# A change to a kernel

A Trainium2 kernel in raw Bass. Each change is traced through the code before it is run; then its result is given, and at the end why.

## The inputs

From the reference program:

~~~python
kernel_name = 'mk_seq_postln_d1_jaxref_r4_12b041'
~~~

The reference program's inputs, by name, type and shape:

~~~text
L0_attn_x: float32 [4, 1024, 512]
L0_attn_Wq: float32 [512, 512]
L0_attn_Wk: float32 [512, 32]
L0_attn_Wv: float32 [512, 32]
L0_attn_Wo: float32 [512, 512]
L0_attn_bo: float32 [512]
L0_ffn_gate_w: float32 [512, 1536]
L0_ffn_up_w: float32 [512, 1536]
L0_ffn_down_w: float32 [1536, 512]
L0_ffn_gate_scale: float32 [1536]
L0_ffn_up_scale: float32 [1536]
L0_ffn_down_scale: float32 [512]
~~~

## The kernel

This version passes the check below. Parts that the changes do not touch are left out, as marked.

~~~python
from contextlib import ExitStack
import numpy as np
import concourse.bass as bass
from concourse import mybir
F32 = mybir.dt.float32
F32R = mybir.dt.float32r
BF16 = mybir.dt.bfloat16
F16 = mybir.dt.float16
I32 = mybir.dt.int32
U8 = mybir.dt.uint8
ALU = mybir.AluOpType
ACT = mybir.ActivationFunctionType
AX_X = mybir.AxisListType.X
P = 128
D = 512
H = 16
HD = 32
ROPE = HD // 2
DC = D // P
I = 1536
IC = I // P
TILES = 2
T = TILES * P
HQ = 4
NQ = H // HQ
SCALE = HD ** -0.5
WEIGHT_SCALE = (1.0, 1.0, SCALE, 1.0)
EPS = 1e-5
NEG = -1e30
X_SCALE = 2.0 ** 11
ROW = HD + ROPE + 1
QE = HD // 4
PARTS = 3
P_SCALE = 2.0 ** 15
EXP_BITS = 0x7F800000
ROUND = 1.5 * 2.0 ** 20
ROUND_MIN = ROUND * 2.0 ** -6
OVER = float(np.float32(np.finfo(np.float32).max / 464))
OVER_BACK = float(np.float32(1.0 / np.float64(OVER)))
HID = 3
CHUNKS = 3 * IC
RING = 7
MAGICS = 3
FIRST = {
    "tensor": """
        XT.0:0 XT.1:0 Q.0:0 KV:0 KT:0 Q.1:0 XT.0:1 XT.1:1 S.0.0:0 S.0.1:0 KV:1 S.0.2:0 S.0.3:0 PT.0.0:0 S.1.0:0
        S.1.1:0 PT.0.1:0 PT.0.2:0 S.1.2:0 PT.0.3:0 S.1.3:0 PV.0:0 Q.0:1 WO.0:0 PT.1.0:0 Q.1:1 PT.1.1:0 PT.1.2:0
        PT.1.3:0 PV.1:0 WO.1:0 X1T.0:0 KT:1 X1T.1:0 S.0.0:1 G.0:0 XT.0:2 U.0:0 G.1:0 S.0.1:1 U.1:0 G.2:0 S.0.2:1 U.2:0
        G.3:0 S.0.3:1 XT.1:2 PT.0.0:1 U.3:0 S.1.0:1 DN.0:0 KV:2 S.1.1:1 G.4:0 U.4:0 G.5:0 PT.0.1:1 DN.1:0 S.1.2:1
        DN.2:0 U.5:0 PT.0.2:1 S.1.3:1 G.6:0 U.6:0 PT.0.3:1 Q.0:2 Q.1:2 PV.0:1 G.7:0 KT:2 DN.3:0
    """,
    "scalar": """
        XT.0:0 SW.2:0 W.0:0 W.1:0 XT.1:0 W.2:0 KV:0 QH.0:0 W.3:0 KH:0 W.4:0 W.5:0 XT.0:1 QH.1:0 W.6:0 KT:0 W.7:0 W.8:0
        W.9:0 W.10:0 XT.1:1 W.11:0 W.12:0 SW.3:0 S.0.0:0 W.13:0 S.0.1:0 E.0.0:0 E.0.1:0 S.0.2:0 W.14:0 S.0.3:0 W.15:0
        E.0.2:0 S.1.0:0 PT.0.0:0 W.16:0 E.0.3:0 W.17:0 PT.0.1:0 S.1.1:0 E.1.0:0 PT.0.2:0 S.1.2:0 KH:1 W.18:0 PT.0.3:0
        W.19:0 S.1.3:0 W.20:0 E.1.1:0 O2.0:0 W.21:0 W.22:0 E.1.2:0 W.23:0 PT.1.0:0 E.1.3:0 W.24:0 PT.1.1:0 QH.0:1
        PT.1.2:0 QH.1:1 PT.1.3:0 W.25:0 KV:1 W.26:0 W.27:0 O2.1:0 W.28:0 X1T.0:0 KT:1 W.29:0 X1T.1:0 S.0.0:1 XT.0:2
        A1.0:0 S.0.1:1 A1.1:0 E.0.0:1 S.0.2:1 B.0:0 E.0.1:1 S.0.3:1 XT.1:2 A1.2:0 B.1:0 PT.0.0:1 S.1.0:1 E.0.2:1
        A1.3:0 B.2:0 S.1.1:1 E.0.3:1 A1.4:0 B.3:0 W.30:0 PT.0.1:1 S.1.2:1 E.1.0:1 PT.0.2:1 S.1.3:1 W.31:0 E.1.1:1
        PT.0.3:1 A1.5:0 A1.6:0 B.4:0 W.32:0 KH:2 E.1.2:1 QH.1:2 QH.0:2 O2.0:1 W.33:0 E.1.3:1 W.34:0 W.35:0 PT.1.0:1
        B.5:0 A1.7:0 KT:2 PT.1.1:1 B.6:0 A1.8:0 PT.1.2:1 B.7:0
# ... lines 62 to 76 left out
    """,
    "gpsimd": """
        W.0:0 QA:0 W.1:0 QH:0 W.2:0 W.3:0 W.4:0 KV:0 W.5:0 W.6:0 W.7:0 W.8:0 W.9:0 W.10:0 W.11:0 W.12:0 W.13:0 N.0.0:0
        W.14:0 N.0.1:0 W.15:0 W.16:0 N.0.2:0 W.17:0 N.0.3:0 XB:0 W.18:0 W.19:0 W.20:0 N.1.0:0 W.21:0 N.1.1:0 QA:1
# ... lines 81 to 91 left out
RAMP = 3
ORDER = {
# ... lines 94 to 122 left out
def steps_of(text):
    steps = []
    for word in text.split():
        name, at = word.split(":")
        name, *args = name.split(".")
        steps.append((int(at), (name, *map(int, args))))
    return steps
def order_of(engine):
    return steps_of(ORDER[engine])
ONCE = ("C", "L", "W", "WE", "WA", "SW")
AGES = 1 + max(age for engine in ORDER for age, _ in order_of(engine))
def layer_kernel(nc, x, wq, wk, wv, wo, bo, gate_w, up_w, down_w, gate_s, up_s, down_s, rows, ident_d, seen_d, out):
    TOKENS = x.shape[0]
    GROUPS = TOKENS // T
    assert TOKENS % T == 0 and GROUPS >= AGES and x.shape[1] == D
    with ExitStack() as ctx:
        def sb(name, shape, dt=F32):
            return ctx.enter_context(nc.sbuf_tensor(name, shape, dt))
        pair = ctx.enter_context(nc.psum_tensor("pair", [P, 2, 512], F32))
        turned = ctx.enter_context(nc.psum_tensor("turned", [P, 2, 512], F32))
        bank_a, bank_b, bank_c, bank_d = pair[:, 0, :], pair[:, 1, :], turned[:, 0, :], turned[:, 1, :]
        gu = ctx.enter_context(nc.psum_tensor("gu", [P, 2, 2, T], F32))
        down = ctx.enter_context(nc.psum_tensor("down", [P, TILES, D], F32))
        wq_hi, wq_lo = sb("wq_hi", [P, DC, D], F32R), sb("wq_lo", [P, DC, D], F32R)
        wkv = sb("wkv", [P, DC, 2, 2 * HD], F32R)
        wkv_hi, wkv_lo = wkv[:, :, 0, :], wkv[:, :, 1, :]
        wo_hi, wo_lo = sb("wo_hi", [P, HQ, D], F32R), sb("wo_lo", [P, HQ, D], F32R)
        gate_q, up_q = sb("gate_q", [P, IC, DC, P], BF16), sb("up_q", [P, IC, DC, P], BF16)
        down_q = sb("down_q", [P, IC, D], F32R)
        ident = sb("ident", [P, P])
        seen_k = sb("seen_k", [P, P])
        seen_h = sb("seen_h", [P, P], F16)
        seen_q = sb("seen_q", [P, P], U8)
        bias_o = sb("bias_o", [P, D])
        scale_d = sb("scale_d", [P, D])
        scale_gu = sb("scale_gu", [P, 2 * IC])
        half_g = sb("half_g", [P, IC])
        half_gu = sb("half_gu", [P, IC])
        minus_half = sb("minus_half", [P, 1])
        eps = sb("eps", [P, 1])
        round_min = sb("round_min", [P, 1])
        stage, magic = sb("stage", [P, RING, 512]), sb("magic", [P, MAGICS, 512])
        mlp_tmp = sb("mlp_tmp", [P, 6 * T + TILES * D])
        tanh_t = mlp_tmp[:, 0:2 * T].rearrange("p (b n) -> p b n", b=2)
        silu_t = mlp_tmp[:, 2 * T:4 * T].rearrange("p (b n) -> p b n", b=2)
        hid_t = mlp_tmp[:, 4 * T:6 * T].rearrange("p (b n) -> p b n", b=2)
        down_t = mlp_tmp[:, 6 * T:6 * T + TILES * D].rearrange("p (a n) -> p a n", a=TILES)
        xin = sb("xin", [P, TILES, D])
        pos = sb("pos", [P, 2, TILES, ROW])
        x1 = sb("x1", [P, 2, TILES, D])
        mask_in = x1[:, 1, 0, 0:P]
        scale_in = x1[0:2 * IC, 1, 1, 0:P]
        xt_hi, xt_lo = sb("xt_hi", [P, DC, T], F32R), sb("xt_lo", [P, DC, T], F32R)
        x1t_hi, x1t_lo = sb("x1t_hi", [P, DC, T], F16), sb("x1t_lo", [P, DC, T], F16)
        turn = sb("turn", [P, 3, T])
        q_cos, q_sin = sb("q_cos", [P, 2, T]), sb("q_sin", [P, 2, T])
        q_parts = sb("q_parts", [P, 2, 4, T], F32R)
        q_stack = sb("q_stack", [P, TILES, H, P], F32R)
        q_bounce = nc.dram_tensor("q_bounce", [2, TILES, 4, QE, H, P], F32, kind="Internal").ap()
        k_part = sb("k_part", [P, TILES, 4, HD])
# ... lines 183 to 200 left out
        def signal(name, per=1):
            return ctx.enter_context(nc.semaphore(name)), per
        def wait(eng, sig, g, k):
            sem, per = sig
            reg, off = g
            at = off * per + k
            if reg is not None:
                assert at > 0
                eng.wait_ge(sem, reg * (2 * per) + at)
            elif at > 0:
                eng.wait_ge(sem, at)
        passed = ctx.enter_context(nc.semaphore("passed"))
        def hold(eng):
            eng.sem_inc(passed, 1)
        x_in = signal("x_in", 48)
        r_in = signal("r_in", 16)
        w_in = [signal(f"w_in_{n}") for n in ("k", "v", "q", "o")]
        ident_in = signal("ident_in")
        scale_gu_in = signal("scale_gu_in")
        seen_in = signal("seen_in")
        c_in = signal("c_in")
        chunk_in = [signal(f"chunk_in{s}") for s in range(RING)]
        y_out = [signal(f"y_out{parity}") for parity in range(2)]
        zeroed = signal("zeroed")
        w_hi = signal("w_hi")
        w_lo = signal("w_lo")
        seen_done = signal("seen_done")
        scales_t = signal("scales_t")
        scales_c = signal("scales_c")
        expo_done = signal("expo_done")
        magic_a, magic_done = signal("magic_a"), signal("magic_done")
        added = signal("added")
        taken = signal("taken")
        quantised = signal("quantised")
        xt_full = signal("xt_full", 2)
        kv_full = signal("kv_full")
        q_full = signal("q_full", 2)
        kt_full = signal("kt_full")
        s_full = signal("s_full", 8)
        pt_full = signal("pt_full", 8)
        pv_done = signal("pv_done", 2)
        wo_full = signal("wo_full", 2)
        x1t_full = signal("x1t_full", 2)
        xt_hi_done = signal("xt_hi_done", 2)
        xt_split = signal("xt_split", 2)
        xb_done = signal("xb_done")
        v_hi_done = signal("v_hi_done")
        k_hi_done = signal("k_hi_done")
        k_rotated = signal("k_rotated")
        kv_read = signal("kv_read")
        k_split = signal("k_split")
# ... lines 252 to 296 left out
        def run(eng, name, step):
            order = order_of(name)
            def peeled(n):
                for age, s in order:
                    if 0 <= n - age < GROUPS:
                        step(s, (None, n - age))
            for group, s in steps_of(FIRST[name]):
                step(s, (None, group))
            for n in range(RAMP, GROUPS + AGES - 1):
                peeled(n)
        def chunk_src(k):
            i, kind = divmod(k, 3)
            if kind == 2:
                return down_w[i * P:(i + 1) * P, :]
            w = (gate_w, up_w)[kind]
            return w.rearrange("(c p) n -> p c n", p=P)[:, :, i * P:(i + 1) * P]
        def chunk_dst(k):
            i, kind = divmod(k, 3)
            return down_q[:, i, :] if kind == 2 else (gate_q, up_q)[kind][:, i, :, :].rearrange("p c n -> p (c n)")
# ... lines 316 to 319 left out
        def query_part(w, c):
            return w[:, c, :].rearrange("p (d h) -> p d h", h=H)
# ... lines 322 to 326 left out
        def _(sp):
# ... lines 328 to 345 left out
            def load_rest(g):
                reg, off = g
                if reg is not None:
                    sp.wait_ge(y_out[off % 2][0], reg * 16 + off // 2 * 16)
                elif off >= 2:
                    sp.wait_ge(y_out[off % 2][0], off // 2 * 16)
                wait(sp, xb_done, g, 0)
                if off == 1 and reg is None:
                    sp.wait_ge(seen_done[0], 2)
                    sp.wait_ge(scales_t[0], 1)
                hold(sp)
                first = off * TILES if reg is None else reg * (2 * TILES) + off * TILES
                sp.dma_start(x1[:, off % 2, :, :], x_t[:, bass.ds(first, TILES), :]).then_inc(r_in[0], 16)
            def park_q(g, half):
                if half == 0:
                    wait(sp, q_rot_hi, g, 1)
                    hold(sp)
                    wait(sp, q_rot_split, g, 1)
                else:
                    wait(sp, q_rest_hi, g, 1)
                    hold(sp)
                    wait(sp, q_rest_split, g, 1)
                hold(sp)
                wait(sp, stacked[0], g, 0)
                hold(sp)
                wait(sp, stacked[1], g, 0)
                hold(sp)
                for v in range(2):
                    for a in range(TILES):
                        sp.dma_start(q_bounce[v, a, 2 * half:2 * half + 2].rearrange("c e h n -> (e h) c n"),
                                     q_parts[:, v, 2 * half:2 * half + 2, a * P:(a + 1) * P].bitcast(F32)).then_inc(parked[a][0], 16)
            def stack_q(g):
                wait(sp, s_full, g, 0)
                hold(sp)
                for a in range(TILES):
                    wait(sp, parked[a], g, 64)
                    hold(sp)
                    for u in range(4):
                        sp.dma_start(q_stack[u * HD:(u + 1) * HD, a, :, :].bitcast(F32),
                                     q_bounce[u % 2, a].rearrange("c e h n -> (c e) h n")).then_inc(stacked[a][0], 16)
            def load_chunk(k):
                if k >= RING:
                    sp.wait_ge(quantised[0], k - RING + 1)
                dst = stage[:, k % RING, :]
                sp.dma_start(dst if k % 3 == 2 else dst.rearrange("p (c n) -> p c n", c=DC),
                             chunk_src(k)).then_inc(chunk_in[k % RING][0], 16)
            def step(s, g):
                if s[0] == "ST":
                    store_y(g)
                elif s[0] == "C":
                    load_chunk(*s[1:])
                elif s[0] == "L":
                    load_weights(*s[1:])
                elif s[0] == "LR":
                    load_rest(g)
                elif s[0] == "QP":
                    park_q(g, *s[1:])
                elif s[0] == "QS":
                    stack_q(g)
                elif g[0] is not None or g[1] > 0:
                    load_x(g)
            sp.dma_start(ident[:], ident_d[:, 0:P]).then_inc(ident_in[0], 16)
            load_x((None, 0))
            sp.dma_start(seen_k[:], seen_d[0]).then_inc(seen_in[0], 16)
            sp.dma_start(mask_in, seen_d[1]).then_inc(seen_in[0], 16)
# ... lines 411 to 414 left out
            def load_weights(n):
                if n == 2:
                    sp.dma_start(wq_stage, wq.rearrange("(c p) n -> p c n", p=P)).then_inc(w_in[n][0], 16)
                elif n == 3:
                    for r in range(NQ):
                        sp.dma_start(wo_stage[r * HD:(r + 1) * HD, :, :],
                                     wo[r * P:(r + 1) * P, :].rearrange("(c d) n -> d c n", d=HD)).then_inc(w_in[n][0], 16)
                else:
                    sp.dma_start(bias_o[:], bo.partition_broadcast(P)).then_inc(c_in[0], 16)
                    sp.dma_start(scale_d[:], down_s.partition_broadcast(P)).then_inc(c_in[0], 16)
            def store_y(g):
                reg, off = g
                wait(sp, y_done, g, 2)
                hold(sp)
                first = off * TILES if reg is None else reg * (2 * TILES) + off * TILES
                sp.dma_start(out_t[:, bass.ds(first, TILES), :], x1[:, off % 2, :, :]).then_inc(y_out[off % 2][0], 16)
# ... lines 431 to 434 left out
        def _(pe):
            def split_product(bank, lhs_hi, lhs_lo, rhs_hi, rhs_lo, n):
                for c in range(n):
                    nc.tensor.matmul(bank, lhs_hi(c), rhs_hi(c), start=(c == 0), stop=False)
                    nc.tensor.matmul(bank, lhs_hi(c), rhs_lo(c), start=False, stop=False)
                    last = nc.tensor.matmul(bank, lhs_lo(c), rhs_hi(c), start=False, stop=(c == n - 1))
                return last
            def step(s, g):
# ... lines 443 to 559 left out
                elif what in ("G", "U"):
                    i, = args
                    u = int(what == "U")
                    if off == 0 and reg is None:
                        pe.wait_ge(quantised[0], 3 * i + u + 1)
                    if i == 0 and u == 0:
                        wait(pe, x1t_split, g, 2)
# ... lines 567 to 569 left out
                    for c in range(DC):
                        nc.tensor.matmul(gu[:, i % 2, u, :], w[:, i, c, :], x1t_hi[:, c, :], start=(c == 0), stop=False)
                        last = nc.tensor.matmul(gu[:, i % 2, u, :], w[:, i, c, :], x1t_lo[:, c, :], start=False,
                                                stop=(c == DC - 1))
                    if u:
                        last.then_inc(gu_full[0], 1)
                elif what == "DN":
                    i, = args
                    if off == 0 and reg is None:
                        pe.wait_ge(quantised[0], 3 * i + 3)
                    wait(pe, hid_split, g, i + 1)
                    if i == 0:
                        wait(pe, down_read, g, 0)
                    for a in range(TILES):
                        for n, part in enumerate((hid_hi, hid_lo)):
                            last = nc.tensor.matmul(down[:, a, :], part[:, i % HID, a * P:(a + 1) * P], down_q[:, i, :],
                                                    start=(i == 0 and n == 0), stop=(i == IC - 1 and n == 1))
                    last.then_inc(down_done[0], 1)
            pe.wait_ge(ident_in[0], 16)
            pe.wait_ge(scale_gu_in[0], 16 * 2)
            nc.tensor.transpose(gu[:, 0, 0, 0:2 * IC], scale_in, ident[0:2 * IC, 0:2 * IC]).then_inc(scales_t[0], 1)
            run(pe, "tensor", step)
        @block.scalar
        def _(act):
            def step(s, g):
                what, args = s[0], s[1:]
                reg, off = g
                par = off % 2
                if what == "W":
                    k, = args
                    t = magic[:, k % MAGICS, :]
                    act.wait_ge(expo_done[0], k + 1)
                    nc.scalar.activation(t, t, ACT.Relu, bias=round_min[:], scale=ROUND).then_inc(magic_a[0], 1)
                    act.wait_ge(magic_a[0], k + 1)
                    nc.scalar.activation(t, t, ACT.Copy, bias=ROUND_MIN).then_inc(magic_done[0], 1)
                elif what == "SW":
                    n, = args
                    act.wait_ge(w_in[n][0], 64 if n == 3 else 16)
                    for hi, _, src in attention_weights[n]:
                        last = nc.scalar.activation(hi, src, ACT.Copy, scale=WEIGHT_SCALE[n])
                    last.then_inc(w_hi[0], 1)
                elif what == "XT":
                    half, = args
                    wait(act, xt_full, g, half + 1)
                    if half == 0:
                        wait(act, q_full, g, 0)
                    nc.scalar.activation(xt_hi[:, 2 * half:2 * half + 2, :].rearrange("p c n -> p (c n)"), bank_d,
                                         ACT.Copy).then_inc(xt_hi_done[0], 1)
                elif what == "KV":
                    wait(act, kv_read, g, 1)
                    wait(act, pv_done, g, -1)
                    nc.scalar.activation(v_parts[:, 2 * par:2 * par + 2, 0, :], v_f[:, 2 * par:2 * par + 2, :],
                                         ACT.Copy).then_inc(v_hi_done[0], 1)
                elif what == "KH":
                    wait(act, k_rotated, g, 1)
                    nc.scalar.activation(k_part[:, :, 0:2, :].bitcast(F32R),
                                         k_rot.unsqueeze(2).broadcast_to([P, TILES, 2, HD]), ACT.Copy).then_inc(k_hi_done[0], 1)
                elif what == "QH":
                    half, = args
                    if half == 0:
                        wait(act, q_rotated, g, 1)
                        wait(act, parked[0], g, 0)
                        wait(act, parked[1], g, 0)
                        nc.scalar.activation(q_parts[:, 0, 0:2, :], q_cos[:], ACT.Copy).then_inc(q_rot_hi[0], 1)
                    else:
                        wait(act, q_full, g, 2)
                        wait(act, parked[0], g, 0)
                        wait(act, parked[1], g, 0)
                        nc.scalar.activation(q_parts[:, 0, 2:4, :], bank_b.rearrange("p (c n) -> p c n", c=2),
                                             ACT.Copy).then_inc(q_rest_hi[0], 1)
                elif what == "KT":
                    wait(act, kt_full, g, 1)
                    nc.scalar.activation(k_stack[:, 2 * par:2 * par + 2, :],
                                         bank_a[:, 0:TILES * P].rearrange("p (a n) -> p a n", a=TILES),
                                         ACT.Copy).then_inc(kt_copied[0], 1)
                elif what == "S":
                    a, r = args
# ... lines 647 to 651 left out
                    nc.scalar.activation(prob_of[a][:, HQ * r:HQ * r + HQ, :], scores[:, :, 0, :], ACT.Identity,
                                         bias=pos[:, par, a, ROW - 1:ROW]).then_inc(prev_copied[0], 1)
                elif what == "E":
                    a, r = args
# ... lines 656 to 660 left out
                elif what == "PT":
# ... lines 662 to 664 left out
                    nc.scalar.activation(pt[:, r, 0, :, :].rearrange("p h n -> p (h n)"), bank_c, ACT.Copy,
                                         scale=P_SCALE).then_inc(pt_hi_done[0], 1)
                elif what == "O2":
                    a, = args
                    wait(act, pv_done, g, a + 1)
                    wait(act, wo_full, g, a)
                    nc.scalar.activation(o_hi[:], bank_d, ACT.Copy, scale=1 / P_SCALE).then_inc(o_hi_done[0], 1)
                elif what == "X1T":
                    a, = args
                    wait(act, x1t_full, g, a + 1)
                    wait(act, gu_full, g, 0)
                    nc.scalar.activation(x1t_hi[:, :, a * P:(a + 1) * P],
                                         turned[:, a, :].rearrange("p (c n) -> p c n", c=DC), ACT.Copy,
                                         scale=X_SCALE).then_inc(x1t_hi_done[0], 1)
                elif what == "A1":
                    i, = args
                    if off == 0 and reg is None and i == 0:
                        act.wait_ge(scales_c[0], 3)
                    wait(act, gu_full, g, i + 1)
                    wait(act, silu_done, g, i - 1)
                    nc.scalar.activation(tanh_t[:, i % 2, :], gu[:, i % 2, 0, :], ACT.Tanh,
                                         scale=half_g[:, i:i + 1]).then_inc(tanh_done[0], 1)
                elif what == "B":
                    i, = args
                    wait(act, hid_done, g, i + 1)
                    wait(act, down_done, g, i + 1 - HID)
                    nc.scalar.activation(hid_hi[:, i % HID, :], hid_t[:, i % 2, :], ACT.Copy).then_inc(hid_hi_done[0], 1)
            step(("SW", 0), (None, 0))
            step(("SW", 1), (None, 0))
            act.wait_ge(zeroed[0], 1)
            run(act, "scalar", step)
        @block.vector
        def _(dve):
            def step(s, g):
                what, args = s[0], s[1:]
                reg, off = g
                par = off % 2
                if what == "WE":
                    k, = args
                    dve.wait_ge(chunk_in[k % RING][0], 16 * (k // RING + 1))
                    if k >= MAGICS:
                        dve.wait_ge(taken[0], k - MAGICS + 1)
                    nc.vector.tensor_scalar(magic[:, k % MAGICS, :].bitcast(I32), stage[:, k % RING, :].bitcast(I32),
                                            EXP_BITS, None, ALU.bitwise_and).then_inc(expo_done[0], 1)
                elif what == "WA":
                    k, = args
                    w, t = stage[:, k % RING, :], magic[:, k % MAGICS, :]
                    dve.wait_ge(magic_done[0], k + 1)
                    nc.vector.tensor_tensor(w, w, t, ALU.add).then_inc(added[0], 1)
                elif what == "SW":
                    n, = args
                    dve.wait_ge(w_hi[0], n + 1)
                    for hi, lo, src in attention_weights[n]:
                        last = nc.vector.scalar_tensor_tensor(out=lo, in0=src, scalar=WEIGHT_SCALE[n], in1=hi.bitcast(F32),
                                                              op0=ALU.mult, op1=ALU.subtract)
                    last.then_inc(w_lo[0], 1)
                elif what == "XT":
                    half, = args
                    wait(dve, xt_hi_done, g, half + 1)
                    nc.vector.tensor_tensor(xt_lo[:, 2 * half:2 * half + 2, :].rearrange("p c n -> p (c n)"), bank_d,
                                            xt_hi[:, 2 * half:2 * half + 2, :].bitcast(F32).rearrange("p c n -> p (c n)"),
                                            ALU.subtract).then_inc(xt_split[0], 1)
                elif what == "KV":
                    wait(dve, x_in, g, 48)
                    wait(dve, kv_full, g, 1)
                    wait(dve, vd_split, g, 0)
                    parts = bank_d[:, 0:TILES * 4 * HD].rearrange("p (a u n) -> p a u n", a=TILES, u=2)
                    kv = kv_f[:, 2 * par:2 * par + 2, :]
                    nc.vector.tensor_copy(kv, parts[:, :, 1, :]).then_inc(kv_own[0], 1)
                    wait(dve, kv_own, g, 1)
                    nc.vector.tensor_tensor(kv, parts[:, :, 0, :], kv, ALU.add).then_inc(kv_read[0], 1)
                    cos, sin = pos[:, par, :, 0:HD], pos[:, par, :, HD:HD + ROPE]
                    wait(dve, kv_read, g, 1)
                    nc.vector.tensor_tensor(k_rot, kv[:, :, 0:HD], cos, ALU.mult).then_inc(kv_own[0], 1)
                    swapped = kv[:, :, 0:ROPE].rearrange("p a (u e) -> p a u e", u=2)[:, :, ::-1, :]
                    nc.vector.tensor_tensor(k_tmp.rearrange("p a (u e) -> p a u e", u=2), swapped,
                                            sin.rearrange("p a (u e) -> p a u e", u=2), ALU.mult).then_inc(kv_own[0], 1)
                    wait(dve, kv_own, g, 3)
                    nc.vector.tensor_tensor(k_rot[:, :, 0:ROPE], k_rot[:, :, 0:ROPE], k_tmp,
                                            ALU.add).then_inc(k_rotated[0], 1)
                elif what == "KH":
                    wait(dve, k_hi_done, g, 1)
                    nc.vector.tensor_tensor(k_part[:, :, 2:4, :], k_rot.unsqueeze(2).broadcast_to([P, TILES, 2, HD]),
                                            k_part[:, :, 0:2, :], ALU.subtract).then_inc(k_split[0], 1)
                elif what == "Q":
                    half, = args
                    if half == 0:
# ... lines 752 to 755 left out
                        nc.vector.tensor_tensor(q_cos[:], two, turn[:, 0:1, :].broadcast_to([P, 2, T]),
                                                ALU.mult).then_inc(q_turned[0], 1)
                        nc.vector.tensor_tensor(q_sin[:], two[:, ::-1, :], turn[:, 1:3, :], ALU.mult).then_inc(q_turned[0], 1)
                    else:
                        wait(dve, q_rest_hi, g, 1)
                        wait(dve, parked[0], g, 0)
                        wait(dve, parked[1], g, 0)
                        nc.vector.tensor_tensor(q_parts[:, 1, 2:4, :], bank_b.rearrange("p (c n) -> p c n", c=2),
                                                q_parts[:, 0, 2:4, :].bitcast(F32), ALU.subtract).then_inc(q_rest_split[0], 1)
                elif what == "S":
                    a, r = args
# ... lines 767 to 781 left out
                elif what == "PT":
                    a, r = args
                    wait(dve, pt_hi_done, g, 4 * a + r + 1)
                    nc.vector.scalar_tensor_tensor(out=pt[:, r, 1, :, :].rearrange("p h n -> p (h n)"), in0=bank_c,
                                                   scalar=P_SCALE,
                                                   in1=pt[:, r, 0, :, :].rearrange("p h n -> p (h n)"),
                                                   op0=ALU.mult, op1=ALU.subtract).then_inc(pt_split[0], 1)
                elif what == "PM":
                    a, r = args
                    wait(dve, pt_split, g, 4 * a + r + 1)
                    nc.vector.tensor_tensor(ptc[:, r, :, :, :].rearrange("p u h n -> p (u h) n"),
                                            pt[:, r, :, :, :].rearrange("p u h n -> p (u h) n"),
                                            seen_h[:].unsqueeze(1).broadcast_to([P, 2 * HQ, P]),
                                            ALU.mult).then_inc(pt_masked[0], 1)
                elif what == "O3":
                    a, = args
                    wait(dve, o_hi_done, g, a + 1)
                    nc.vector.scalar_tensor_tensor(out=o_lo[:], in0=bank_d, scalar=1 / P_SCALE, in1=o_hi[:].bitcast(F32),
                                                   op0=ALU.mult, op1=ALU.subtract).then_inc(o_split[0], 1)
                elif what == "LN1":
                    a, = args
                    y = x1[:, par, a, :]
                    wait(dve, wo_full, g, a + 1)
                    wait(dve, xb_done, g, 1)
                    nc.vector.tensor_tensor(y, bank_c, y, ALU.add).then_inc(wo_added[0], 1)
                elif what == "LNS":
                    a, = args
# ... lines 809 to 814 left out
                elif what == "LN2":
# ... lines 816 to 819 left out
                    nc.vector.tensor_scalar(y, y, mean_var[:, a, 0:1], rstd[:, a:a + 1], ALU.subtract,
                                            ALU.mult).then_inc(x1_done[0], 1)
                elif what == "X1T":
                    a, = args
                    wait(dve, x1t_hi_done, g, a + 1)
                    nc.vector.scalar_tensor_tensor(out=x1t_lo[:, :, a * P:(a + 1) * P],
                                                   in0=turned[:, a, :].rearrange("p (c n) -> p c n", c=DC),
                                                   scalar=X_SCALE, in1=x1t_hi[:, :, a * P:(a + 1) * P], op0=ALU.mult,
                                                   op1=ALU.subtract).then_inc(x1t_split[0], 1)
                elif what == "A1":
                    i, = args
                    wait(dve, tanh_done, g, i + 1)
                    nc.vector.scalar_tensor_tensor(out=silu_t[:, i % 2, :], in0=tanh_t[:, i % 2, :], scalar=1.0,
                                                   in1=gu[:, i % 2, 0, :], op0=ALU.add, op1=ALU.mult).then_inc(silu_done[0], 1)
                elif what == "A2":
                    i, = args
                    wait(dve, silu_done, g, i + 1)
                    wait(dve, hid_split, g, i - 1)
                    nc.vector.scalar_tensor_tensor(out=hid_t[:, i % 2, :], in0=gu[:, i % 2, 1, :],
                                                   scalar=half_gu[:, i:i + 1], in1=silu_t[:, i % 2, :], op0=ALU.mult,
                                                   op1=ALU.mult).then_inc(hid_done[0], 1)
                elif what == "Y":
                    a, = args
                    if off == 0 and reg is None:
                        dve.wait_ge(c_in[0], 16 * 2)
                    wait(dve, down_done, g, IC)
                    nc.vector.tensor_tensor(down_t[:, a, :], down[:, a, :], scale_d[:], ALU.mult).then_inc(down_read[0], 1)
                elif what == "YA":
                    a, = args
                    y = x1[:, par, a, :]
                    wait(dve, down_read, g, a + 1)
                    wait(dve, x1_done, g, a + 1)
                    nc.vector.tensor_tensor(y, down_t[:, a, :], y, ALU.add).then_inc(y_added[0], 1)
                elif what == "YS":
                    a, = args
                    wait(dve, y_added, g, a + 1)
                    nc.vector.bn_stats(stats2[:, a, :], x1[:, par, a, :]).then_inc(stats2_own[0], 1)
                    wait(dve, stats2_own, g, a + 1)
                    hold(dve)
                    nc.vector.bn_aggr(mean_var2[:, a, :], stats2[:, a, :]).then_inc(var2_done[0], 1)
                elif what == "YN":
# ... lines 861 to 863 left out
                    wait(dve, var2_done, g, a + 1)
                    nc.vector.tensor_scalar(y, y, mean_var2[:, a, 0:1], rstd2[:, a:a + 1], ALU.subtract,
                                            ALU.mult).then_inc(y_done[0], 1)
            step(("SW", 0), (None, 0))
            step(("SW", 1), (None, 0))
            dve.wait_ge(seen_in[0], 16 * 2)
            nc.vector.tensor_copy(seen_q[:], mask_in).then_inc(seen_done[0], 1)
# ... lines 871 to 873 left out
            dve.wait_ge(scales_c[0], 1)
            nc.vector.tensor_scalar(half_g[:], scale_gu[:, 0:IC], 0.5 / X_SCALE, None, ALU.mult).then_inc(scales_c[0], 1)
            dve.wait_ge(scales_c[0], 2)
            nc.vector.scalar_tensor_tensor(out=half_gu[:], in0=half_g[:], scalar=1.0 / X_SCALE,
                                           in1=scale_gu[:, IC:2 * IC], op0=ALU.mult, op1=ALU.mult).then_inc(scales_c[0], 1)
            dve.wait_ge(scales_c[0], 3)
            dve.wait_ge(seen_done[0], 2)
            run(dve, "vector", step)
        @block.gpsimd
        def _(pool):
            def inverse_root(var, r, g, own, at, done):
                nc.gpsimd.tensor_tensor(r, var, eps[:], ALU.add).then_inc(own[0], 1)
                wait(pool, own, g, at)
                nc.gpsimd.tensor_tensor(r, r, minus_half[:], ALU.pow).then_inc(done[0], 1)
            def step(s, g):
                what, args = s[0], s[1:]
                reg, off = g
                par = off % 2
                if what == "W":
                    k, = args
                    w, t = stage[:, k % RING, :], magic[:, k % MAGICS, :]
                    pool.wait_ge(added[0], k + 1)
                    nc.gpsimd.tensor_tensor(w, w, t, ALU.subtract).then_inc(taken[0], 1)
                    pool.wait_ge(taken[0], k + 1)
                    nc.gpsimd.tensor_scalar(chunk_dst(k), w, OVER, OVER_BACK, ALU.mult,
                                            ALU.mult).then_inc(quantised[0], 1)
                elif what == "XB":
                    if off == 0 and reg is None:
                        pool.wait_ge(c_in[0], 16 * 2)
                    wait(pool, r_in, g, 16)
                    nc.gpsimd.tensor_tensor(x1[:, par, :, :], x1[:, par, :, :], bias_o[:].unsqueeze(1).broadcast_to([P, TILES, D]),
                                            ALU.add).then_inc(xb_done[0], 1)
                elif what == "KV":
                    wait(pool, v_hi_done, g, 1)
                    new = slice(2 * par, 2 * par + 2)
                    nc.gpsimd.tensor_tensor(v_parts[:, new, 1, :], v_f[:, new, :], v_parts[:, new, 0, :],
                                            ALU.subtract).then_inc(v_own[0], 1)
                    nc.gpsimd.tensor_tensor(v_rest[:], v_f[:, new, :], v_parts[:, new, 0, :],
                                            ALU.subtract).then_inc(v_own[0], 1)
                    for a in range(TILES):
                        here = 2 * par + a
                        nc.gpsimd.tensor_tensor(vd[:, a, :], v_f[:, here, :], v_f[:, (here - 1) % 4, :],
                                                ALU.subtract)
                        nc.gpsimd.tensor_tensor(vd_parts[:, here, 0, :], v_f[:, here, :], v_f[:, (here - 1) % 4, :],
                                                ALU.subtract).then_inc(vd_own[0], 1)
                    wait(pool, v_own, g, 2)
                    nc.gpsimd.tensor_tensor(v_parts[:, new, 2, :], v_rest[:], v_parts[:, new, 1, :], ALU.subtract)
                    wait(pool, vd_own, g, 2)
                    nc.gpsimd.tensor_tensor(vd_parts[:, new, 1, :], vd[:], vd_parts[:, new, 0, :],
                                            ALU.subtract).then_inc(vd_own[0], 1)
                    nc.gpsimd.tensor_tensor(vd_rest[:], vd[:], vd_parts[:, new, 0, :],
                                            ALU.subtract).then_inc(vd_own[0], 1)
                    wait(pool, vd_own, g, 4)
                    nc.gpsimd.tensor_tensor(vd_parts[:, new, 2, :], vd_rest[:], vd_parts[:, new, 1, :],
                                            ALU.subtract).then_inc(vd_split[0], 1)
                elif what == "QA":
                    wait(pool, q_turned, g, 2)
                    nc.gpsimd.tensor_tensor(q_cos[:], q_cos[:], q_sin[:], ALU.add).then_inc(q_rotated[0], 1)
                elif what == "QH":
                    wait(pool, q_rot_hi, g, 1)
                    wait(pool, parked[0], g, 0)
                    wait(pool, parked[1], g, 0)
                    nc.gpsimd.tensor_tensor(q_parts[:, 1, 0:2, :], q_cos[:], q_parts[:, 0, 0:2, :].bitcast(F32),
                                            ALU.subtract).then_inc(q_rot_split[0], 1)
                elif what == "N":
                    a, r = args
                    wait(pool, recip_done, g, 4 * a + r + 1)
                    p4 = prob_of[a][:, HQ * r:HQ * r + HQ, :]
                    nc.gpsimd.tensor_tensor(p4, p4, recip_of[a][:, HQ * r:HQ * r + HQ].unsqueeze(2)
                                            .broadcast_to([P, HQ, P]), ALU.mult).then_inc(normalised[0], 1)
                elif what == "LNS":
                    a, = args
                    wait(pool, var_done, g, a + 1)
                    inverse_root(mean_var[:, a, 1:2], rstd[:, a:a + 1], g, root_own, a + 1, rstd_done)
                elif what == "B":
                    i, = args
                    wait(pool, hid_hi_done, g, i + 1)
                    nc.gpsimd.tensor_tensor(hid_lo[:, i % HID, :], hid_t[:, i % 2, :], hid_hi[:, i % HID, :].bitcast(F32),
                                            ALU.subtract).then_inc(hid_split[0], 1)
                elif what == "YS":
                    a, = args
                    wait(pool, var2_done, g, a + 1)
                    inverse_root(mean_var2[:, a, 1:2], rstd2[:, a:a + 1], g, root2_own, a + 1, rstd2_done)
            nc.gpsimd.memset(v_parts[:], 0.0)
            nc.gpsimd.memset(k_stack[:].bitcast(F32), 0.0)
            nc.gpsimd.memset(v_f[:], 0.0)
            nc.gpsimd.memset(round_min[:], -ROUND_MIN)
            nc.gpsimd.memset(eps[:], EPS)
            nc.gpsimd.memset(minus_half[:], -0.5).then_inc(zeroed[0], 1)
            pool.wait_ge(seen_in[0], 16 * 2)
            pool.wait_ge(zeroed[0], 1)
            run(pool, "gpsimd", step)
_INS = ["L0_attn_x", "L0_attn_Wq", "L0_attn_Wk", "L0_attn_Wv", "L0_attn_Wo", "L0_attn_bo", "L0_ffn_gate_w",
        "L0_ffn_up_w", "L0_ffn_down_w", "L0_ffn_gate_scale", "L0_ffn_up_scale", "L0_ffn_down_scale"]
def constants(batch, length):
    half = ROPE // 2
    inv_freq = np.exp(-np.log(np.float32(10000.0)) * (np.arange(0, ROPE, 2, dtype=np.float32) / np.float32(ROPE)))
    theta = np.arange(length, dtype=np.float32)[:, None] * inv_freq.astype(np.float32)[None, :]
    rows = np.zeros((length, ROW), np.float32)
    rows[:, 0:half] = rows[:, half:ROPE] = np.cos(theta)
    rows[:, ROPE:HD] = 1.0
    rows[:, HD:HD + half] = -np.sin(theta)
    rows[:, HD + half:HD + ROPE] = np.sin(theta)
    rows[:P, ROW - 1] = NEG
    at = np.arange(P)
    seen = (at[:, None] <= at[None, :]).astype(np.float32)
    turn = np.stack([np.cos(theta), -np.sin(theta), np.sin(theta)]).transpose(2, 0, 1)
    turn = np.repeat(np.tile(turn, (1, 1, batch)), H, axis=0).reshape(P, -1)
    ident = np.concatenate([np.eye(P, dtype=np.float32), turn], axis=1)
    return np.tile(rows, (batch, 1)), ident, np.stack([seen, seen.T.copy()])
def kernel(**inputs):
    import concourse.bacc as _bacc
    from concourse.bass_utils import run_bass_kernel_spmd as _run
    nc = _bacc.Bacc("TRN2", target_bir_lowering=False, num_devices=1, dynamic_dma_scratch_size=512)
    arrays, args = {}, []
    def give(name, a):
        arrays[name] = a
        args.append(nc.dram_tensor(name, a.shape, mybir.dt.from_np(a.dtype), kind="ExternalInput").ap())
# ... lines 992 to 999 left out
    args.append(nc.dram_tensor("out_0", (batch * length, width), F32, kind="ExternalOutput").ap())
# ... lines 1001 to 1004 left out
~~~

## The check

Each version is built for the chip and then run in the instruction-level simulator with its race detector on. The run must end, and the outputs must be finite and agree with the reference within bounds. A version can fail by a data race, a semaphore race, a deadlock, NaN or inf, wrong values, a read of memory that it has not written, or a refusal by the build. The simulator fills memory that was never written with NaN and refuses most reads of bytes that still belong to an earlier tile.

## Change 1, to the kernel above

~~~diff
--- before.py
+++ after.py
@@ -6,6 +6,7 @@
 F32R = mybir.dt.float32r
 BF16 = mybir.dt.bfloat16
 F16 = mybir.dt.float16
+F8 = mybir.dt.float8e4
 I32 = mybir.dt.int32
 U8 = mybir.dt.uint8
 ALU = mybir.AluOpType
@@ -32,15 +33,13 @@
 QE = HD // 4
 PARTS = 3
 P_SCALE = 2.0 ** 15
-EXP_BITS = 0x7F800000
-ROUND = 1.5 * 2.0 ** 20
-ROUND_MIN = ROUND * 2.0 ** -6
+SPLIT = 128.0
 OVER = float(np.float32(np.finfo(np.float32).max / 464))
 OVER_BACK = float(np.float32(1.0 / np.float64(OVER)))
 HID = 3
 CHUNKS = 3 * IC
 RING = 7
-MAGICS = 3
+FACTORS = 3
 FIRST = {
     "tensor": """
         XT.0:0 XT.1:0 Q.0:0 KV:0 KT:0 Q.1:0 XT.0:1 XT.1:1 S.0.0:0 S.0.1:0 KV:1 S.0.2:0 S.0.3:0 PT.0.0:0 S.1.0:0
@@ -160,8 +159,9 @@
         half_gu = sb("half_gu", [P, IC])
         minus_half = sb("minus_half", [P, 1])
         eps = sb("eps", [P, 1])
-        round_min = sb("round_min", [P, 1])
-        stage, magic = sb("stage", [P, RING, 512]), sb("magic", [P, MAGICS, 512])
+        stage = sb("stage", [P, RING, 512])
+        near, far = sb("near", [P, FACTORS, 512], F8), sb("far", [P, FACTORS, 512], F8)
+        grid = sb("grid", [P, FACTORS, 512], BF16)
         mlp_tmp = sb("mlp_tmp", [P, 6 * T + TILES * D])
         tanh_t = mlp_tmp[:, 0:2 * T].rearrange("p (b n) -> p b n", b=2)
         silu_t = mlp_tmp[:, 2 * T:4 * T].rearrange("p (b n) -> p b n", b=2)
@@ -227,10 +227,8 @@
         seen_done = signal("seen_done")
         scales_t = signal("scales_t")
         scales_c = signal("scales_c")
-        expo_done = signal("expo_done")
-        magic_a, magic_done = signal("magic_a"), signal("magic_done")
-        added = signal("added")
-        taken = signal("taken")
+        near_done, far_done = signal("near_done"), signal("far_done")
+        gridded = signal("gridded")
         quantised = signal("quantised")
         xt_full = signal("xt_full", 2)
         kv_full = signal("kv_full")
@@ -385,7 +383,9 @@
                                      q_bounce[u % 2, a].rearrange("c e h n -> (c e) h n")).then_inc(stacked[a][0], 16)
             def load_chunk(k):
                 if k >= RING:
-                    sp.wait_ge(quantised[0], k - RING + 1)
+                    sp.wait_ge(near_done[0], k - RING + 1)
+                    hold(sp)
+                    sp.wait_ge(far_done[0], k - RING + 1)
                 dst = stage[:, k % RING, :]
                 sp.dma_start(dst if k % 3 == 2 else dst.rearrange("p (c n) -> p c n", c=DC),
                              chunk_src(k)).then_inc(chunk_in[k % RING][0], 16)
@@ -597,11 +597,11 @@
                 par = off % 2
                 if what == "W":
                     k, = args
-                    t = magic[:, k % MAGICS, :]
-                    act.wait_ge(expo_done[0], k + 1)
-                    nc.scalar.activation(t, t, ACT.Relu, bias=round_min[:], scale=ROUND).then_inc(magic_a[0], 1)
-                    act.wait_ge(magic_a[0], k + 1)
-                    nc.scalar.activation(t, t, ACT.Copy, bias=ROUND_MIN).then_inc(magic_done[0], 1)
+                    act.wait_ge(chunk_in[k % RING][0], 16 * (k // RING + 1))
+                    if k >= FACTORS:
+                        act.wait_ge(gridded[0], k - FACTORS + 1)
+                    nc.scalar.activation(far[:, k % FACTORS, :], stage[:, k % RING, :], ACT.Abs,
+                                         scale=1 / SPLIT, saturate=False).then_inc(far_done[0], 1)
                 elif what == "SW":
                     n, = args
                     act.wait_ge(w_in[n][0], 64 if n == 3 else 16)
@@ -702,15 +702,21 @@
                 if what == "WE":
                     k, = args
                     dve.wait_ge(chunk_in[k % RING][0], 16 * (k // RING + 1))
-                    if k >= MAGICS:
-                        dve.wait_ge(taken[0], k - MAGICS + 1)
-                    nc.vector.tensor_scalar(magic[:, k % MAGICS, :].bitcast(I32), stage[:, k % RING, :].bitcast(I32),
-                                            EXP_BITS, None, ALU.bitwise_and).then_inc(expo_done[0], 1)
+                    if k >= FACTORS:
+                        hold(dve)
+                        dve.wait_ge(gridded[0], k - FACTORS + 1)
+                    nc.vector.tensor_scalar(near[:, k % FACTORS, :], stage[:, k % RING, :], SPLIT, -SPLIT, ALU.min,
+                                            ALU.max, saturate=False).then_inc(near_done[0], 1)
                 elif what == "WA":
                     k, = args
-                    w, t = stage[:, k % RING, :], magic[:, k % MAGICS, :]
-                    dve.wait_ge(magic_done[0], k + 1)
-                    nc.vector.tensor_tensor(w, w, t, ALU.add).then_inc(added[0], 1)
+                    dve.wait_ge(near_done[0], k + 1)
+                    dve.wait_ge(far_done[0], k + 1)
+                    if k >= FACTORS:
+                        hold(dve)
+                        dve.wait_ge(quantised[0], k - FACTORS + 1)
+                    nc.vector.scalar_tensor_tensor(out=grid[:, k % FACTORS, :], in0=far[:, k % FACTORS, :], scalar=1.0,
+                                                   in1=near[:, k % FACTORS, :], op0=ALU.max,
+                                                   op1=ALU.mult).then_inc(gridded[0], 1)
                 elif what == "SW":
                     n, = args
                     dve.wait_ge(w_hi[0], n + 1)
@@ -891,11 +897,8 @@
                 par = off % 2
                 if what == "W":
                     k, = args
-                    w, t = stage[:, k % RING, :], magic[:, k % MAGICS, :]
-                    pool.wait_ge(added[0], k + 1)
-                    nc.gpsimd.tensor_tensor(w, w, t, ALU.subtract).then_inc(taken[0], 1)
-                    pool.wait_ge(taken[0], k + 1)
-                    nc.gpsimd.tensor_scalar(chunk_dst(k), w, OVER, OVER_BACK, ALU.mult,
+                    pool.wait_ge(gridded[0], k + 1)
+                    nc.gpsimd.tensor_scalar(chunk_dst(k), grid[:, k % FACTORS, :], OVER, OVER_BACK, ALU.mult,
                                             ALU.mult).then_inc(quantised[0], 1)
                 elif what == "XB":
                     if off == 0 and reg is None:
@@ -957,7 +960,6 @@
             nc.gpsimd.memset(v_parts[:], 0.0)
             nc.gpsimd.memset(k_stack[:].bitcast(F32), 0.0)
             nc.gpsimd.memset(v_f[:], 0.0)
-            nc.gpsimd.memset(round_min[:], -ROUND_MIN)
             nc.gpsimd.memset(eps[:], EPS)
             nc.gpsimd.memset(minus_half[:], -0.5).then_inc(zeroed[0], 1)
             pool.wait_ge(seen_in[0], 16 * 2)
~~~

### Trace

1. The diff, in order.
- Constants: `F8` is added. `EXP_BITS`, `ROUND`, `ROUND_MIN` and `MAGICS` go, while `SPLIT = 128.0` and `FACTORS = 3` come in.
- Buffers: `round_min` and `magic` go. `near`, `far` (fp8, [P,3,512]) and `grid` (bf16, [P,3,512]) come in. `stage` is kept.
- Semaphores: `expo_done`, `magic_a`, `magic_done`, `added`, `taken` go. `near_done`, `far_done`, `gridded` come in.
- SP `load_chunk`: the wait on `quantised` becomes waits on `near_done` and `far_done`.
- ACT `W`: reads `stage` and writes `far`.
- DVE `WE`: reads `stage` and writes `near`. DVE `WA`: reads both and writes `grid`.
- Pool `W`: one op, from `grid` to `chunk_dst(k)`. The `round_min` memset is removed.

2. Space per partition. `magic` held 3·512·4 = 6144 bytes. The new tensors hold 1536 + 1536 + 3072 = 6144 bytes. `round_min` is gone, so the sum does not grow. Semaphores drop by two.

3. Values, old form. The exponent mask gives 2^e, and the magic is max(1.5·2^(20+e), 1.5·2^14). Adding it and taking it away rounds w to a step of 2^(e-3), with a floor of 2^-9. That is a grid of three mantissa bits with lowest exponent -6.

4. Values, new form. For |w| <= 128, `near` is w on the fp8 grid and `far` is at most 1, so `scalar=1.0` with `ALU.max` gives 1 and `grid` equals `near`. At w = 127, `near` is 128; the old step at e = 6 is 8, which also gives 128. For w = 130, `near` = 128 and `far` = round(1.0156) = 1, so the result is 128; the old step of 16 gives 128. For w = -300, `near` = -128 and |w|/128 = 2.34375. The step there is 0.25, so `far` = 2.25 and the product is -288. The old step of 32 on 300 gives 288 (9.375 rounds to 9). These agree.

5. Could the edge at 464 move? 464/128 = 3.625, the midpoint of 3.5 and 3.75. The even mantissa is 3.5, so the result is 448. The old sum rounds 14.5 to 14, also 448. Just above, 480 comes out both ways and `OVER` times 480 overflows both ways. Should the cast to `far` reach its own largest value, the product is still far above 464 and overflows as before. `grid` in bf16 holds a four-bit significand exactly. The product of `far` (four bits) and 128 needs no more, and for small w the factor is exactly 1. No value differs, provided that the fp8 write rounds to nearest even and keeps subnormals. The Trainium skill, on scalar operands in "VectorE: DVE Perf Modes", says compute is fp32 internally; it does not spell out the rounding of the fp8 output.

6. Stage slots. Chunk 0 lands in slot 0 with `chunk_in[0]` = 16. WE.0 waits for 16 and ACT W.0 waits for `16 * (k // RING + 1)` = 16. Chunk 7 reuses slot 0 after `near_done` >= 1 and `far_done` >= 1. Does anything else still read or write `stage`? WA now reads only `far` and `near`, and Pool reads only `grid`. Both readers are covered. Chunk 20: slot 6, both readers wait for 48, and the load needs both counters at 14, which chunk 13 supplies. Chunk 35: slot 0, wait for 96, load after both reach 29 (chunk 28, the previous user).

7. Can `chunk_in[0]` be met by two loads' increments? Load 7 starts after both chunk-0 consumers have completed, hence after both passed their waits at 16. The increments toward 32 cannot mix with those toward 16. The page "DMA: Bandwidth & Descriptors" of the Trainium skill warns about two DMAs in flight sharing a semaphore; here only one is in flight per slot. The new ACT waiter is protected by the `far_done` wait.

8. `near` and `far` slots. WE.3 overwrites slot 0 after `gridded` >= 1, which WA.0 raises on completion. ACT W.3 waits for the same value before overwriting `far` slot 0. At k = 35 both wait for 33, raised by WA.32, and slot 2 was last read by WA.32. Within DVE, WA.k waits for `near_done` >= k+1, so the same-engine read-after-write has its semaphore. `far_done` >= k+1 covers ACT's output.

9. `grid` slots. WA.3 waits for `quantised` >= 1, raised by the Pool op that read slot 0. WA.35 waits for 33, raised by Pool W.32. Pool W.k waits for `gridded` >= k+1. The removed `taken` wait joined two Pool ops; only one op is left, so no dependency remains there. Every byte of a `grid` slot is written before its first read.

10. Could the fixed orders now cycle? WE.k needs WA.(k-3) earlier in DVE's queue. Formerly WE.k needed `taken` of k-3, which needed `added` from WA.(k-3), so that order already has WA.(k-3) first. ACT W.k formerly needed WE.k, hence the same WA.(k-3). WA.k needs Pool W.(k-3) complete. Formerly WE.k, which comes before WA.k, needed the first half of Pool W.(k-3), whose second half waited only on that half. SP needs two counters that both precede the old `quantised`: Pool W.j needed WE.j, ACT W.j and WA.j. Each new edge lies inside an old chain, so the left-out orders cannot close a new cycle.

11. `hold` adds increments to `passed`, on which no printed line waits. The doubled waits at WA (`near_done`, `far_done`, then `hold`, then `quantised`) are ordinary sequencer waits, and DVE KV already issues three in a row.

12. Operand rules. WE reads fp32 SBUF and writes fp8 with two immediates. WA takes two fp8 SBUF inputs, both starting at partition 0, so the differing-quadrant hang of the VectorE page cannot arise. ACT uses `Abs` with an immediate scale and an SBUF destination; the skill's ScalarE page lists abs as a filler in every table set. Pool reads bf16 SBUF and writes bf16 or F32R in SBUF, as `chunk_dst` did before. Shapes are all [P,512]. Is `saturate=False` accepted by both builders? The printed lines have no other use and the Trainium skill does not say, so this remains a risk and not a finding.

13. Removed `round_min` memset: its only printed reader was the old ACT `W`. The `zeroed` increment stays on the `minus_half` memset, so `act.wait_ge(zeroed[0], 1)` still fires. Whether left-out lines name `magic` cannot be settled; no printed line still does. PE's waits on `quantised` for G, U and DN still follow the last write of each weight chunk.

14. Weighing. No slot lacks a wait, no edge is new in direction, and the arithmetic matches at the edges. The riskiest new access is ACT's read of `stage` racing SP's reload, and `sp.wait_ge(far_done[0], k - RING + 1)` closes it. The remainder is the `saturate` keyword and the fp8 cast. The forecast is that the version passes.

Verdict before the run: it passes the check (chance of passing: 84 in 100).

### Result

The version passed the check.

## Why change 1 passed

A near version failed with a data race:

~~~text
RaceCondition: Single-core race (core 0)
WRITE(near) without proper synchronization with prior op READ(near) which is DVE instruction #35, but this WRITE is only synchronized with DVE instructions through #33.
Prior Instruction I-13385 : DVE TensorScalarPtr wait:S[quantised]>=3 out=[dt.bfloat16@grid_set+1024:[[1536, 128], [1, 512]]] in=[dt.float8e4@far_set+1024:[[1536, 128], [1, 512]], 1, dt.float8e4@near_set+1024:[[1536, 128], [1, 512]]] op0=AluOpType.max reverse0=False op1=AluOpType.mult reverse1=False apply_transpose=False is_tensor_scalar_addr=False is_scalar_tensor_tensor=True is_tensor_tensor_scan=False negate_second_output=False  update:S[gridded]++1
[cut]
~~~

From that version to this one:

~~~diff
--- before.py
+++ after.py
@@ -703,4 +703,7 @@
                     k, = args
                     dve.wait_ge(chunk_in[k % RING][0], 16 * (k // RING + 1))
+                    if k >= FACTORS:
+                        hold(dve)
+                        dve.wait_ge(gridded[0], k - FACTORS + 1)
                     nc.vector.tensor_scalar(near[:, k % FACTORS, :], stage[:, k % RING, :], SPLIT, -SPLIT, ALU.min,
                                             ALU.max, saturate=False).then_inc(near_done[0], 1)
~~~

The place most likely to break is the reuse of a `near` slot inside the DVE queue. WA.k reads `near[:, k % FACTORS, :]`, and WE.(k+3) overwrites the same slot. No other engine stands between these two DVE instructions. `dve.wait_ge(gridded[0], k - FACTORS + 1)` in `WE` orders them, because WA's completion raises `gridded`.

The near version lacks exactly this guarded wait and its `hold(dve)`. Its message names a WRITE(near) against a prior READ(near), DVE instruction #35, with synchronization only through #33. The prior instruction waits for `quantised` >= 3 and reads `near_set+1024`. That fits WA.5 (5 - 3 + 1 = 3, slot 5 % 3 = 2). The write is likely WE.8, which uses the same slot; the message does not print it. In the passing version WE.8 waits for `gridded` >= 6, which WA.5 supplies.

The rule comes from the message: queue position on DVE alone does not order a write after an earlier read. The old kernel had the wait on `taken` in `WE`, which covered its `magic` slot.

`far` slots are covered by ACT's own `gridded` wait, `grid` slots by `quantised`, and `stage` slots by `near_done` and `far_done` in `load_chunk`.

The trace in hindsight. The forecast was right. Step 8 decided it: WE.3 waits for `gridded` >= 1 from WA.0, and WE.35 waits for 33 from WA.32. That is the very wait whose absence fails in the near version. Step 14 names ACT's read of `stage` as the riskiest access; the near run broke on `near` instead, though step 8 had closed that one.

The recounts hold: 6144 bytes on both sides, chunk 20 at 48 and 14, chunk 35 at 96 and 29, -300 giving -288, and 464 giving 448. The pass settles, for the build and simulator, that `saturate=False` is accepted, that the fp8 cast agrees with the reference within the bounds on the test's inputs, and that the partly left-out orders, on which step 10 reasoned, do not deadlock. The chip's own rounding is not run.

To carry over. When a rotating buffer becomes one that a single engine both fills and reads, check that the refill comes behind a wait from which the completion of that engine's own last read of the slot follows, directly or through other engines, or behind an explicit drain, since this checker does not take DVE queue order as protection for the overwrite.
